# A change to a kernel

A Trainium2 kernel in raw Bass. Each change is traced through the code before it is run; then its result is given, and at the end why.

## The inputs

From the reference program:

~~~python
kernel_name = 'mk_perceiver_d2_seqx_r4_cd0ff4'
~~~

The reference program's inputs, by name, type and shape:

~~~text
x: float32 [8, 64, 256]
ctx_1024: float32 [8, 1601, 256]
L0_xattn_Wq: float32 [256, 256]
L0_xattn_bq: float32 [256]
L0_xattn_Wk: float32 [256, 256]
L0_xattn_bk: float32 [256]
L0_xattn_Wv: float32 [256, 256]
L0_xattn_bv: float32 [256]
L0_xattn_Wo: float32 [256, 256]
L0_xattn_bo: float32 [256]
L0_attn_Wq: float32 [256, 256]
L0_attn_Wk: float32 [256, 256]
L0_attn_Wv: float32 [256, 256]
L0_attn_Wo: float32 [256, 256]
L0_attn_lambda_q1: float32 [16]
L0_attn_lambda_k1: float32 [16]
L0_attn_lambda_q2: float32 [16]
L0_attn_lambda_k2: float32 [16]
L0_attn_ln_w: float32 [32]
L0_attn_ln_b: float32 [32]
L0_ffn_Wr: float32 [256, 8]
L0_ffn_W1: float32 [8, 256, 1024]
L0_ffn_b1: float32 [8, 1024]
L0_ffn_W2: float32 [8, 1024, 256]
L0_ffn_b2: float32 [8, 256]
L1_xattn_w_sim: float32 [768]
L1_xattn_b_sim: float32 [1]
L1_xattn_W_qv: float32 [1024, 256]
L1_xattn_b_qv: float32 [256]
L1_attn_qK: float32 [256, 256]
L1_attn_qV: float32 [256, 256]
L1_attn_kK: float32 [256, 256]
L1_attn_kV: float32 [256, 256]
L1_attn_vK: float32 [256, 256]
L1_attn_vV: float32 [256, 256]
L1_attn_pK: float32 [256, 256]
L1_attn_pV: float32 [256, 256]
L1_attn_fK: float32 [1024, 256]
L1_attn_fV: float32 [1024, 256]
L1_ffn_w_gate: float32 [704, 256]
L1_ffn_w_up: float32 [704, 256]
L1_ffn_w_down: float32 [256, 704]
~~~

## The kernel

This version passes the check below. Parts that the changes do not touch are left out, as marked.

~~~python
import math
from contextlib import ExitStack
import numpy as np
import concourse.bass as bass
from concourse import mybir
F32 = mybir.dt.float32
BF16 = mybir.dt.bfloat16
ALU = mybir.AluOpType
ACT = mybir.ActivationFunctionType
AXX = mybir.AxisListType.X
B, S, D = 8, 64, 256
SC = 1601
P = 128
TILES = B * S // P
# ... lines 15 to 79 left out
def cross_attention(nc, ctx, sb, sem, io, X, consts, ccol, bf_ident, half_neg):
    st = ExitStack()
    tile = lambda name, shape, dt=F32: st.enter_context(nc.sbuf_tensor(name, shape, dt))
    bank = lambda name: st.enter_context(nc.psum_tensor(name, [P, 512], F32))
# ... lines 84 to 121 left out
    hT = out_space[:, TILES * D:2 * TILES * D].rearrange("p (c n) -> p c n", c=2)
# ... lines 123 to 156 left out
    with nc.Block() as block:
# ... lines 158 to 247 left out
        def _(act):
# ... lines 249 to 255 left out
            def leading_part(t, idx):
# ... lines 257 to 262 left out
                if idx < 4:
                    a, w = KCOLS[idx]
                    half = (t.k + 1) % 2
                    nc.scalar.activation(K_hi[:, a:a + w], f_bank[idx % 3][:, 0:w], ACT.Identity,
                                         bias=bqk[:, 1, half:half + 1]).then_inc(hi_done, 1)
# ... lines 268 to 291 left out
        def _(dve):
            own = [0]
# ... lines 294 to 366 left out
            def step(t):
# ... lines 368 to 374 left out
                for c in range(NCH):
# ... lines 376 to 405 left out
                    if c == 11 and n >= 2:
                        dve.wait_ge(ex2_written, t.lin(1, -1))
                        dve.wait_ge(oT_free, t.lin(16, -16))
                        for g in range(2):
                            q = 2 * t.parity2 + g
                            nc.vector.tensor_scalar(oT[:, g, :], m_bank[1][0:S, g * S:(g + 1) * S],
                                                    bv[:, q:q + 1], None, ALU.add).then_inc(oT_ready, 1)
            run_steps(dve, step)
            for t in range(TILES):
                dve.wait_ge(out_written, t + 1)
                dve.wait_ge(xb_done, TILES)
                nc.vector.tensor_tensor(X[:, t, :], X[:, t, :], f_bank[t % 3][:, 0:D], ALU.add).then_inc(x_done, 1)
# ... lines 418 to 588 left out
class Stage:
    def __init__(self, nc, name, semaphores, side="left"):
        self.nc, self.name, self.stack, self.semaphores, self.side = nc, name, ExitStack(), semaphores, side
    def tile(self, name, shape, dt=F32):
        return self.stack.enter_context(self.nc.sbuf_tensor(f"{self.name}_{name}", shape, dt, side=self.side))
    def banks(self, name, n, dt=F32):
        return self.stack.enter_context(self.nc.psum_tensor(f"{self.name}_{name}", [P, n, 512], dt))
    def sem(self, name):
        return self.semaphores.take(f"{self.name}_{name}")
    def part(self, name):
        return Stage(self.nc, name, self.semaphores, self.side)
    def close(self):
        self.stack.close()
# ... lines 602 to 605 left out
class Own:
    def __init__(self, eng, sem):
        self.eng, self.sem, self.n = eng, sem, 0
    def __call__(self, ins):
        self.n += 1
        ins.then_inc(self.sem, 1)
        self.eng.wait_ge(self.sem, self.n)
def normalized(w, name, X, h, hT, ident, half_neg, before=None, load=None, also=None):
# ... lines 614 to 617 left out
def normalize_block(nc, s, X, h, hT, ident, half_neg, before, load, also):
# ... lines 619 to 621 left out
    bank = s.banks("T", 2)
    own, var_ready, rstd_ready, h_ready = s.sem("own"), s.sem("var_ready"), s.sem("rstd_ready"), s.sem("h_ready")
    t_written, copied = s.sem("t_written"), s.sem("copied")
    with nc.Block() as block:
        @block.vector
        def _(dve):
# ... lines 628 to 634 left out
            nc.vector.tensor_scalar(rstd[:, :], mv[:, :, 1], EPS, None, ALU.add).then_inc(var_ready, 1)
# ... lines 636 to 642 left out
            nc.vector.tensor_copy(hT[:, 0, :], bank[:, 0, :]).then_inc(copied, 1)
        if load is not None:
            @block.sync
            def _(sp):
                load(sp)
        @block.gpsimd
        def _(pool):
            if before is not None:
                before.zero(pool)
            pool.wait_ge(var_ready, 1)
            nc.gpsimd.tensor_tensor(rstd[:, :], rstd[:, :], half_neg[:, 0:TILES], ALU.pow).then_inc(rstd_ready, 1)
            if also is not None:
                pool.wait_ge(rstd_ready, 1)
                also(pool)
# ... lines 657 to 659 left out
        def _(pe):
            for kc in range(2):
                for t in range(TILES):
                    if kc == 0:
                        pe.wait_ge(h_ready, t + 1)
                    last = nc.tensor.transpose(bank[:, kc, t * P:(t + 1) * P], h[:, t, kc * P:(kc + 1) * P], ident)
                last.then_inc(t_written, 1)
        @block.scalar
        def _(act):
            act.wait_ge(t_written, 2)
            nc.scalar.activation(hT[:, 1, :], bank[:, 1, :], ACT.Copy).then_inc(copied, 1)
def transposed(w, name, src, dst, n, ident):
    nc = w.nc
    s = w.part(name)
    bank = s.banks("T", 4)
    t_written, copied = s.sem("t_written"), [s.sem("copied_v"), s.sem("copied_s")]
    with nc.Block() as block:
        @block.tensor
        def _(pe):
            for j in range(n):
                if j >= 4:
                    pe.wait_ge(copied[j % 2], j // 2 - 1)
                for t in range(TILES):
                    last = nc.tensor.transpose(bank[:, j % 4, t * P:(t + 1) * P], src[:, t, j * P:(j + 1) * P], ident)
                last.then_inc(t_written, 1)
        @block.vector
        def _(dve):
            for j in range(0, n, 2):
                dve.wait_ge(t_written, j + 1)
                nc.vector.tensor_copy(dst[:, j, :], bank[:, j % 4, :]).then_inc(copied[0], 1)
        @block.scalar
        def _(act):
            for j in range(1, n, 2):
                act.wait_ge(t_written, j + 1)
                nc.scalar.activation(dst[:, j, :], bank[:, j % 4, :], ACT.Copy).then_inc(copied[1], 1)
    s.close()
def memory_products(w, name, hT, jobs, ident, scale, loaded):
# ... lines 697 to 700 left out
    AHEAD = 2 if nb == 1 else 1
    R = AHEAD + 1
# ... lines 703 to 711 left out
    own, S_written, max_ready, exp_done = s.sem("own"), s.sem("S_written"), s.sem("max_ready"), s.sem("exp_done")
# ... lines 713 to 715 left out
    for _, job in units:
        fills.append(fills[-1] + -(-job[2] // 512))
    with nc.Block() as block:
        @block.tensor
        def _(pe):
            def scores(u):
                t, (KT, V, n, out) = units[u]
                if u >= R:
                    pe.wait_ge(exp_done, u + 1 - R)
# ... lines 725 to 760 left out
        def _(dve):
            link = Own(dve, own)
            def maxima(u):
# ... lines 764 to 768 left out
                nc.vector.tensor_scalar(neg[u % R][:, :], top[u % R][:, :], -scale, None, ALU.mult).then_inc(max_ready, 1)
            def result(u):
# ... lines 771 to 779 left out
                else:
                    nc.vector.scalar_tensor_tensor(out=dst, in0=src, scalar=inv[u % 2][:, 0:1], in1=plus,
                                                   op0=ALU.mult, op1=ALU.add).then_inc(O_read, 1)
# ... lines 783 to 797 left out
        def _(act):
            for u, (t, (KT, V, n, out)) in enumerate(units):
                act.wait_ge(max_ready, u + 1)
                if u >= R:
                    act.wait_ge(O_read, u + 1 - R)
                w = min(n, 512)
                src = S_bank[:, (u % R) * nb:(u % R) * nb + -(-n // 512), 0:w]
                nc.scalar.activation(prob[u % R][:, 0:n].rearrange("p (a b) -> p a b", b=w), src, ACT.Exp,
                                     bias=neg[u % R][:, 0:1], scale=scale, accum_out=total[u % R][:, :]).then_inc(exp_done, 1)
    s.close()
def small_attention(w, name, QK, V, after, vd, per, q_scale, causal, head_mask, ident, load=None):
    nc = w.nc
    s = w.part(name)
    G = 16
# ... lines 812 to 824 left out
    own, q_written, q_copied, kB_ready = s.sem("own"), s.sem("q_written"), s.sem("q_copied"), s.sem("kB_ready")
    zeroed, S_written, S_read, diff_ready, exp_done = (
        s.sem(n) for n in ("zeroed", "S_written", "S_read", "diff_ready", "exp_done"))
# ... lines 828 to 830 left out
    with nc.Block() as block:
        if load is not None:
            @block.sync
            def _(sp):
                load(sp)
# ... lines 836 to 942 left out
        def _(act):
            def queries(t):
# ... lines 945 to 950 left out
                nc.scalar.activation(kT[t % 2][:, :, :].rearrange("p a b -> p (a b)"), q_bank[:, t % 2, 2 * P:4 * P],
                                     ACT.Copy).then_inc(q_copied, 1)
# ... lines 953 to 965 left out
            for t in range(TILES):
# ... lines 967 to 970 left out
                for q in (1, 3):
                    f = 4 * t + q
                    act.wait_ge(T_written, f + 1)
                    nc.scalar.activation(probT[t % 2][:, 4 * q:4 * q + 4, :].rearrange("p a b -> p (a b)"),
                                         T_bank[:, f % 2, :], ACT.Copy).then_inc(T_copied[1], 1)
# ... lines 976 to 1002 left out
class DifferentialNorm:
# ... lines 1004 to 1018 left out
    def start(self, dve, link):
# ... lines 1020 to 1022 left out
        nc.vector.tensor_reduce(self.dots[:, :], self.prod[:, :, :], AXX, ALU.add).then_inc(self.dots_ready, 1)
# ... lines 1024 to 1031 left out
    def tile(self, link, t, src, read):
        nc = self.nc
        halves = lambda a: a.rearrange("p (a g) -> p a g", a=2)
        wide = lambda a: halves(a).unsqueeze(3).to_broadcast([P, 2, 4, 32])
        heads = lambda a: a[:, t, :, :].rearrange("p (a g) d -> p a g d", a=2)
        o1, o2 = self.o1[:, t, :, :], self.o2[:, t, :, :]
        link(nc.vector.reciprocal(halves(self.inv[:, t, :]), src[:, :, :, 32]))
        link(nc.vector.tensor_scalar(self.inv[:, t, 1::2], self.inv[:, t, 1::2], self.lam[:, 0:1], None, ALU.mult))
        nc.vector.tensor_tensor(heads(self.o1), src[:, :, 0::2, 0:32], wide(self.inv[:, t, 0::2]), ALU.mult)
        nc.vector.tensor_tensor(heads(self.o2), src[:, :, 1::2, 0:32], wide(self.inv[:, t, 1::2]), ALU.mult).then_inc(read, 1)
        link.eng.wait_ge(read, t + 1)
        link(nc.vector.tensor_tensor(o1, o1, o2, ALU.subtract))
        link(nc.vector.tensor_tensor(o2, o1, o1, ALU.mult))
        link(nc.vector.tensor_reduce(self.ms[:, t, :], o2, AXX, ALU.add))
        nc.vector.tensor_scalar(self.ms[:, t, :], self.ms[:, t, :], 1.0 / 32, 1e-8, ALU.mult, ALU.add).then_inc(self.ms_ready, 1)
# ... lines 1047 to 1071 left out
    def tile(self, link, t, src, read):
        halves = lambda a: a.rearrange("p (a g) -> p a g", a=2)
        link(self.nc.vector.reciprocal(halves(self.inv[:, t, :]), src[:, :, :, 16]))
        self.nc.vector.tensor_tensor(self.o[:, t, :].rearrange("p (a g d) -> p a g d", a=2, d=16), src[:, :, :, 0:16],
                                     halves(self.inv[:, t, :]).unsqueeze(3).to_broadcast([P, 2, 8, 16]),
                                     ALU.mult).then_inc(read, 1)
def differential_attention(nc, w, X, c, before, prefetch):
# ... lines 1079 to 1082 left out
    hT = w.tile("hT", [P, 2, 512])
    QK = w.tile("QK", [P, TILES, 512])
    V = w.tile("V", [P, TILES, 8, 33])
    after = DifferentialNorm(w, c)
    normalized(w, "da_n", X, h, hT, c.ident, c.half_neg, before, w.load)
    s = w.part("da_p")
    qk_bank, v_bank = s.banks("qk", 2), s.banks("v", 2)
    turned = [s.tile(f"turned{n}", [P, 32, HD]) for n in range(2)]
    qk_written, v_written, turned_ready, qk_ready, v_copied, ones = (
        s.sem(n) for n in ("qk_written", "v_written", "turned_ready", "qk_ready", "v_copied", "ones"))
    with nc.Block() as block:
        @block.tensor
        def _(pe):
            pe.wait_ge(w_in, 64)
            for t in range(TILES):
                if t >= 2:
                    pe.wait_ge(turned_ready, 3 * (t - 1))
                for kc in range(2):
                    last = nc.tensor.matmul(qk_bank[:, t % 2, :], hT[:, kc, t * P:(t + 1) * P], Wqk[:, kc, :],
# ... lines 1102 to 1105 left out
                for kc in range(2):
                    last = nc.tensor.matmul(v_bank[:, t % 2, 0:D], hT[:, kc, t * P:(t + 1) * P], Wv[:, kc, :],
# ... lines 1108 to 1110 left out
        def _(dve):
            for t in range(TILES):
                dve.wait_ge(qk_written, t + 1)
                if t >= 2:
                    dve.wait_ge(qk_ready, t - 1)
                src = qk_bank[:, t % 2, :].rearrange("p (g d) -> p g d", d=HD)
                cos = c.cos.unsqueeze(1).to_broadcast([P, 32, HD])
                nc.vector.tensor_tensor(QK[:, t, :].rearrange("p (g d) -> p g d", d=HD), src, cos,
                                        ALU.mult).then_inc(turned_ready, 1)
                for e in range(2):
                    sin = c.sin[:, e::2].unsqueeze(1).to_broadcast([P, 32, HD // 2])
                    nc.vector.tensor_tensor(turned[t % 2][:, :, e::2], src[:, :, 1 - e::2], sin,
                                            ALU.mult).then_inc(turned_ready, 1)
        @block.gpsimd
        def _(pool):
            nc.gpsimd.memset(V[:, :, :, 32:33], 1.0).then_inc(ones, 1)
            for t in range(TILES):
                pool.wait_ge(turned_ready, 3 * t + 3)
                nc.gpsimd.tensor_tensor(QK[:, t, :], QK[:, t, :], turned[t % 2][:, :, :].rearrange("p g d -> p (g d)"),
                                        ALU.add).then_inc(qk_ready, 1)
        @block.scalar
        def _(act):
            for t in range(TILES):
                act.wait_ge(v_written, t + 1)
                nc.scalar.activation(V[:, t, :, 0:32], v_bank[:, t % 2, 0:D].rearrange("p (h d) -> p h d", d=32),
                                     ACT.Copy).then_inc(v_copied, 1)
    s.close()
    small_attention(w, "da_a", QK, V, after, 32, 2, HD ** -0.25, None, c.head, c.ident, prefetch)
    s = w.part("da_o")
    oT = s.tile("oT", [P, 2, 512])
    bank = s.banks("T", 2)
    y_bank = s.banks("y", 2)
    t_written, oT_ready, y_written, y_added = (s.sem(n) for n in ("t_written", "oT_ready", "y_written", "y_added"))
    with nc.Block() as block:
        @block.vector
        def _(dve):
            dve.wait_ge(t_written, 1)
            nc.vector.tensor_copy(oT[:, 0, :], bank[:, 0, :]).then_inc(oT_ready, 1)
            for t in range(TILES):
                dve.wait_ge(y_written, t + 1)
                nc.vector.tensor_tensor(X[:, t, :], X[:, t, :], y_bank[:, t % 2, 0:D], ALU.add).then_inc(y_added, 1)
        @block.scalar
        def _(act):
            act.wait_ge(t_written, 2)
            nc.scalar.activation(oT[:, 1, :], bank[:, 1, :], ACT.Copy).then_inc(oT_ready, 1)
        @block.tensor
        def _(pe):
# ... lines 1158 to 1164 left out
            for t in range(TILES):
                if t >= 2:
                    pe.wait_ge(y_added, t - 1)
                for kc in range(2):
                    last = nc.tensor.matmul(y_bank[:, t % 2, 0:D], oT[:, kc, t * P:(t + 1) * P], Wo[:, kc, :],
                                            start=(kc == 0), stop=(kc == 1))
                last.then_inc(y_written, 1)
    s.close()
    w.close()
# ... lines 1174 to 1184 left out
def parameter_attention(nc, w, X, c, before):
# ... lines 1186 to 1188 left out
    hT = w.tile("hT", [P, 2, 512])
# ... lines 1190 to 1192 left out
    x2 = w.tile("x2", [P, TILES, D])
    xin = w.tile("xin", [P, TILES, D])
    normalized(w, "pa_i", X, xin, None, c.ident, c.half_neg, before)
    ones, both = w.sem("ones"), w.sem("both")
    def set_ones(pool):
        nc.gpsimd.memset(V[:, :, :, 16:17], 1.0).then_inc(ones, 1)
    normalized(w, "pa_n", xin, h, hT, c.ident, c.half_neg, also=set_ones)
    def to_v(t):
        return V[:, t, :, 0:16], None
    memory_products(w, "pa_m", hT, [
        (KT["q"], VV["q"], D, lambda t: (QK[:, t, 0:D], None)),
        (KT["k"], VV["k"], D, lambda t: (QK[:, t, D:2 * D], None)),
        (KT["v"], VV["v"], D, to_v)], c.ident, D ** -0.5, [mem_in[n] for n in "qkv"])
    small_attention(w, "pa_a", QK, V, Divided(w, o), 16, 1, HD ** -0.5, c.causal, c.head, c.ident)
    transposed(w, "pa_t", o, hT, 2, c.ident)
    memory_products(w, "pa_q", hT, [(KT["p"], VV["p"], D, lambda t: (x2[:, t, :], xin[:, t, :]))], c.ident, D ** -0.5, [mem_in["p"]])
    def add_inputs(pool):
        nc.gpsimd.tensor_tensor(o[:, :, :], x2[:, :, :], X[:, :, :], ALU.add).then_inc(both, 1)
    normalized(w, "pa_r", x2, h, hT, c.ident, c.half_neg, also=add_inputs)
    memory_products(w, "pa_f", hT, [(KT["f"], VV["f"], 1024, lambda t: (X[:, t, :], o[:, t, :]))], c.ident, D ** -0.5, [mem_in["f"]])
# ... lines 1213 to 1219 stand in the diff
    w.b1 = w.tile("b1", [P, E, NCHUNK])
    w.b2 = w.tile("b2", [P, E, D])
    w.W1 = [w.tile(f"w1_{n}", [P, 2, DI]) for n in range(EXPERT_RING)]
    w.W2 = [w.tile(f"w2_{n}", [P, NCHUNK, D]) for n in range(EXPERT_RING)]
    w.w1_in = [w.sem(f"w1_in{n}") for n in range(EXPERT_RING)]
    w.w2_in = [w.sem(f"w2_in{n}") for n in range(EXPERT_RING)]
    w.small_in = w.sem("small_in")
    def load_expert(sp, e):
        r = e % EXPERT_RING
        sp.dma_start(w.W1[r][:, :, :], chunks(io["L0_ffn_W1"][e])).then_inc(w.w1_in[r], 16)
        sp.dma_start(w.W2[r][:, :, :], chunks(io["L0_ffn_W2"][e])).then_inc(w.w2_in[r], 16)
    def load(sp):
        sp.dma_start(w.Wr[:, :, :], chunks(io["L0_ffn_Wr"])).then_inc(w.small_in, 16)
        with nc.allow_non_contiguous_dma("one bias per partition"):
            for e in range(E):
                sp.dma_start(w.b1[:, e, :], io["L0_ffn_b1"][e].rearrange("(c p) -> p c", p=P)).then_inc(w.small_in, 16)
        sp.dma_start(w.b2[:, :, :].rearrange("p e d -> p (e d)"),
                     one_row(io["L0_ffn_b2"].rearrange("e d -> (e d)")).to_broadcast([P, E * D])).then_inc(w.small_in, 16)
        for e in range(EXPERT_RING):
            load_expert(sp, e)
    w.load, w.load_expert = load, load_expert
    return w
def experts(nc, w, X, c, before, prefetch, spare_work):
    Wr, b1, b2, W1, W2 = w.Wr, w.b1, w.b2, w.W1, w.W2
    w1_in, w2_in, small_in = w.w1_in, w.w2_in, w.small_in
    h = w.tile("h", [P, TILES, D])
    hT = w.tile("hT", [P, 2, 512])
    sm = w.tile("sm", [P, TILES, E])
    all_sm = w.tile("all_sm", [P, E, 512])
# ... lines 1249 to 1277 stand in the diff
            for e in range(E):
                if e >= 2:
                    pe.wait_ge(spread, e - 1)
                for t in range(TILES):
                    last = nc.tensor.transpose(b_bank[:, e % 2, t * P:(t + 1) * P], sm[:, t, e:e + 1].to_broadcast([P, P]),
# ... lines 1283 to 1313 stand in the diff
            dve.wait_ge(ex_ready, 1)
            link(nc.vector.tensor_reduce(den[:, :], ex[:, :, :], AXX, ALU.add))
            link(nc.vector.reciprocal(den[:, :], den[:, :]))
            nc.vector.tensor_tensor(sm[:, :, :], ex[:, :, :], den[:, :].unsqueeze(2).to_broadcast([P, TILES, E]),
                                    ALU.mult).then_inc(sm_ready, 1)
# ... lines 1319 to 1339 stand in the diff
                last.then_inc(pick_ready, 1)
            compare(0)
            for e in range(E):
# ... lines 1343 to 1348 stand in the diff
        @block.scalar
        def _(act):
            act.wait_ge(diff_ready, 1)
            nc.scalar.activation(ex[:, :, :], ex[:, :, :], ACT.Exp).then_inc(ex_ready, 1)
# ... lines 1353 to 1460 stand in the diff
MT = 32
def similarity_weights(nc, io, side):
    w = Stage(nc, "sa", Semaphores(nc), side)
    w.wsim = w.tile("wsim", [P, 3, 2])
    w.bsim = w.tile("bsim", [P, 1])
    w.Wqv = w.tile("wqv", [P, 8, D])
    w.bqv = w.tile("bqv", [P, D])
    w.ctxb = [w.tile(f"ctx{n}", [P, NCH, D]) for n in range(CTX_AHEAD)]
    w.small_in, w.wqv_in = w.sem("small_in"), w.sem("wqv_in")
    w.ctx_in = [w.sem(f"ctx_in{n}") for n in range(CTX_RING)]
    def load_ctx(sp, b):
        src, r = io["ctx_1024"][b], b % CTX_RING
        sp.dma_start(w.ctxb[r][:, 0:NCH - 1, :], chunks(src[0:SC - TAIL, :])).then_inc(w.ctx_in[r], 16)
        sp.dma_start(w.ctxb[r][0:TAIL, NCH - 1, :], src[SC - TAIL:SC, :]).then_inc(w.ctx_in[r], 16)
    def load(sp):
        with nc.allow_non_contiguous_dma("one weight per partition"):
            for n in range(3):
                sp.dma_start(w.wsim[:, n, :], io["L1_xattn_w_sim"][n * D:(n + 1) * D].rearrange("(c p) -> p c", p=P)
                             ).then_inc(w.small_in, 16)
        sp.dma_start(w.bsim[:, :], one_row(io["L1_xattn_b_sim"]).to_broadcast([P, 1])).then_inc(w.small_in, 16)
# ... lines 1481 to 1486 left out
def similarity_attention(nc, w, X, c, before, prefetch):
# ... lines 1488 to 1491 left out
    hT = w.tile("hT", [P, 2, 512])
# ... lines 1493 to 1497 left out
    normalized(w, "sa_n", X, h, hT, c.ident, c.half_neg, before, load_more)
    s = w.part("sa_s")
    T_bank = s.banks("T", 2)
    S_bank = s.banks("S", 4)
    O_bank = s.banks("O", 1)
    M_bank = s.banks("M", 1)
# ... lines 1504 to 1521 left out
    own, hw_ready, T_written, T_copied_v, T_copied_s, S_written, S_read, max_ready, exp_done = (
        s.sem(n) for n in ("own", "hw_ready", "T_written", "T_copied_v", "T_copied_s", "S_written", "S_read", "max_ready", "exp_done"))
    P_written, P_copied, O_written, hq_ready, c_written, cadd_ready = (
        s.sem(n) for n in ("P_written", "P_copied", "O_written", "hq_ready", "c_written", "cadd_ready"))
    mr, mt_written, md, me, mb, mback, battr, blk_ready, bar_written = (
        s.sem(n) for n in ("mr", "mt_written", "md", "me", "mb", "mback", "battr", "blk_ready", "bar_written"))
# ... lines 1528 to 1530 left out
    def schedule(t):
# ... lines 1532 to 1535 left out
        return [(kind, n) for kind, n in order if kind != "T" or t + 1 < TILES]
    def next_group(t, n):
        return 2 * t + 2 + n // NT, n % NT
    with nc.Block() as block:
        @block.sync
        def _(sp):
            for b in range(CTX_RING, B):
                sp.wait_ge(O_written, (b - CTX_RING) // 2 + 1)
                load_ctx(sp, b)
            prefetch(sp)
        @block.tensor
        def _(pe):
# ... lines 1548 to 1559 left out
            def scores(t):
# ... lines 1561 to 1563 left out
                for n, (a, wd) in enumerate(KCOLS):
                    if t >= 1:
                        pe.wait_ge(exp_done, 4 * (t - 1) + n + 1)
                    for kc in range(2):
                        for b in range(2):
                            last = nc.tensor.matmul(S_bank[b * S:(b + 1) * S, n, 0:wd],
                                                    hw[:, kc, t * P + b * S:t * P + (b + 1) * S], cT[b][:, kc, a:a + wd],
                                                    start=(kc == 0), stop=(kc == 1), skip_group_check=True)
# ... lines 1572 to 1582 left out
            def values(t, g):
# ... lines 1584 to 1587 left out
                for cc in range(c0, c0 + m):
                    wd = width(cc)
                    for b in range(2):
                        last = nc.tensor.matmul(O_bank[b * S:(b + 1) * S, 0, 0:D], probT[0:wd, cc, b * S:(b + 1) * S],
                                                ctxb[(2 * t + b) % CTX_RING][0:wd, cc, :], start=(cc == 0),
                                                stop=(cc == NCH - 1), skip_group_check=True)
# ... lines 1594 to 1596 left out
            for t in range(TILES):
                for kc in range(2):
                    last = nc.tensor.matmul(M_bank[:, 0, t:t + 1], hT[:, kc, t * P:(t + 1) * P], wsim[:, 0, kc:kc + 1],
                                            start=(kc == 0), stop=(kc == 1))
            last.then_inc(c_written, 1)
# ... lines 1602 to 1624 left out
        def _(dve):
# ... lines 1626 to 1628 left out
            for kc in range(2):
                nc.vector.tensor_scalar(hw[:, kc, :], hT[:, kc, :], wsim[:, 2, kc:kc + 1], wsim[:, 1, kc:kc + 1],
                                        ALU.mult, ALU.add).then_inc(hw_ready, 1)
            dve.wait_ge(c_written, 1)
            nc.vector.tensor_scalar(cadd[:, :], M_bank[:, 0, 0:TILES], bsim[:, 0:1], None, ALU.add).then_inc(cadd_ready, 1)
# ... lines 1634 to 1671 left out
            nc.vector.tensor_tensor(row_max[:, 0:TILES], row_max[:, 0:TILES], cadd[:, :], ALU.add).then_inc(mr, 1)
# ... lines 1673 to 1694 left out
        def _(act):
            def copy_ctx(b, g):
# ... lines 1697 to 1701 left out
                nc.scalar.activation(cT[b % 2][:, half, c0 * P:c0 * P + wd], T_bank[:, g % 2, 0:wd],
                                     ACT.Copy).then_inc(T_copied_s, 1)
# ... lines 1704 to 1725 left out
    y_bank = y.banks("y", 2)
    y_written, y_added, xb_ready = y.sem("written"), y.sem("added"), y.sem("xb_ready")
    with nc.Block() as block:
        @block.tensor
        def _(pe):
            pe.wait_ge(wqv_in, 32)
            for t in range(TILES):
                if t >= 2:
                    pe.wait_ge(y_added, t - 1)
                for j in range(8):
                    src = hT[:, j, t * P:(t + 1) * P] if j < 2 else featT[:, j - 2, t * P:(t + 1) * P]
                    last = nc.tensor.matmul(y_bank[:, t % 2, 0:D], src, Wqv[:, j, :], start=(j == 0), stop=(j == 7))
                last.then_inc(y_written, 1)
        @block.gpsimd
        def _(pool):
            pool.wait_ge(wqv_in, 32)
            for t in range(TILES):
                nc.gpsimd.tensor_tensor(X[:, t, :], X[:, t, :], bqv[:, :], ALU.add).then_inc(xb_ready, 1)
        @block.vector
        def _(dve):
            dve.wait_ge(xb_ready, TILES)
            for t in range(TILES):
                dve.wait_ge(y_written, t + 1)
                nc.vector.tensor_tensor(X[:, t, :], X[:, t, :], y_bank[:, t % 2, 0:D], ALU.add).then_inc(y_added, 1)
# ... lines 1750 to 1772 left out
        link(nc.vector.tensor_reduce(scale, blocks(src), AXX, ALU.max, apply_absolute_value=True))
# ... lines 1774 to 1781 left out
        v, magic, scale, _ = self.parts(n)
# ... lines 1783 to 1793 left out
def feed_forward_weights(nc, io, side):
# ... lines 1795 to 1806 left out
    def quantize(tile, n, loaded, count):
        def part(link):
            link.eng.wait_ge(loaded, count)
            cols = tile[:, :, :].rearrange("p a b -> p (a b)")[:, n * DF:(n + 1) * DF]
            link(w.quantizer.run(link, cols, cols, DF))
# ... lines 1812 to 1816 left out
def fp4_feed_forward(nc, w, X, c, before):
# ... lines 1818 to 1821 left out
    hT = w.tile("hT", [P, 2, 512])
# ... lines 1823 to 1826 left out
    y_bank = s.banks("y", 2)
# ... lines 1828 to 1834 left out
    own, x_quant, t_written, t_copied = (s.sem(n) for n in ("own", "x_quant", "t_written", "t_copied"))
    rounded, pool_own = s.sem("rounded"), s.sem("pool_own")
    gu_written, silu_done, gated, h_quant, y_written, y_added = (
        s.sem(n) for n in ("gu_written", "silu_done", "gated", "h_quant", "y_written", "y_added"))
    fills = []
    for c0 in range(0, GU_CH, 4):
        for kc in range(2):
# ... lines 1842 to 1848 left out
    for kc in range(2):
# ... lines 1850 to 1852 left out
    with nc.Block() as block:
        @block.vector
        def _(dve):
# ... lines 1856 to 1874 left out
            for t in range(TILES):
                dve.wait_ge(y_written, t + 1)
                nc.vector.tensor_tensor(X[:, t, :], X[:, t, :], y_bank[:, t % 2, 0:D], ALU.add).then_inc(y_added, 1)
        @block.gpsimd
        def _(pool):
            link = Own(pool, pool_own)
            for t in range(TILES - 1):
                pool.wait_ge(rounded, t + 1)
                if t >= 2:
                    pool.wait_ge(t_written, first_h + H_FILLS * (t - 1))
                hidden_q[t % 2].scaled(nc.gpsimd, link, hq[t % 2][:, :], DF).then_inc(h_quant, 1)
                pool.wait_ge(h_quant, t + 1)
        @block.tensor
        def _(pe):
# ... lines 1889 to 1912 left out
            def outputs(t):
                pe.wait_ge(t_copied, first_h + 2 * t + 2)
                if t >= 2:
                    pe.wait_ge(y_added, t - 1)
                for j in range(DF_CH):
                    wd = min(P, DF - j * P)
                    last = nc.tensor.matmul(y_bank[:, t % 2, 0:D], hqT[t % 2][0:wd, j, :], downT[0:wd, j, :],
                                            start=(j == 0), stop=(j == DF_CH - 1))
                last.then_inc(y_written, 1)
# ... lines 1922 to 1936 left out
        def _(act):
# ... lines 1938 to 1943 left out
            for f, (is_x, parts, wd, dst) in enumerate(fills):
                act.wait_ge(t_written, f + 1)
                nc.scalar.activation(dst, T_bank[0:wd, f % 2, 0:len(parts) * P], ACT.Copy).then_inc(t_copied, 1)
            silu(0)
            silu(1)
            for t in range(TILES):
# ... lines 1950 to 1953 left out
                if t >= 2:
                    act.wait_ge(y_written, t - 1)
                nc.scalar.activation(hqT[t % 2][:, 0:4, :].rearrange("p a b -> p (a b)"), T_bank[:, f % 2, :],
                                     ACT.Copy).then_inc(t_copied, 1)
                act.wait_ge(t_written, f + 2)
                nc.scalar.activation(hqT[t % 2][:, 4, :], T_bank[:, (f + 1) % 2, 0:P], ACT.Copy)
                nc.scalar.activation(hqT[t % 2][0:REST, 5, :], T_bank[0:REST, (f + 1) % 2, P:2 * P], ACT.Copy).then_inc(t_copied, 1)
# ... lines 1961 to 1970 left out
        self.same_batch, self.after = block("same_batch"), block("after")
        self.slot_col, self.slot_row = block("slot_col"), block("slot_row")
def perceiver_layers(nc, io):
    _, columns = shape_tables()
    ctx = ExitStack()
    sb = lambda name, shape, dt=F32: ctx.enter_context(nc.sbuf_tensor(name, shape, dt))
    sem = lambda name: ctx.enter_context(nc.semaphore(name))
    X = sb("X", [P, TILES, D])
# ... lines 1979 to 1982 left out
    cross_attention(nc, ctx, sb, sem, io, X, early, columns, bf_ident, half_neg)
# ... lines 1984 to 1993 left out
    experts(nc, top_k, X, c, differential.semaphores, similarity.load, feed_forward.quantize)
    parameter = parameter_weights(nc, io, "right")
    similarity_attention(nc, similarity, X, c, top_k.semaphores, parameter.load)
    parameter_attention(nc, parameter, X, c, similarity.semaphores)
    fp4_feed_forward(nc, feed_forward, X, c, parameter.semaphores)
    with nc.Block() as block:
        @block.sync
        def _(sp):
            sp.dma_start(io["out"].rearrange("b s d -> (b s) d").rearrange("(t p) d -> p t d", p=P),
                         X[:, :, :]).then_inc(stored, 16)
            sp.wait_ge(stored, 16)
# ... lines 2005 to 2026 left out
~~~

## The check

Each version is built for the chip and then run in the instruction-level simulator with its race detector on. The run must end, and the outputs must be finite and agree with the reference within bounds. A version can fail by a data race, a semaphore race, a deadlock, NaN or inf, wrong values, a read of memory that it has not written, or a refusal by the build. The simulator fills memory that was never written with NaN and refuses most reads of bytes that still belong to an earlier tile.

## Change 1, to the kernel above

~~~diff
--- before.py
+++ after.py
@@ -1213,7 +1213,7 @@
     w.close()
 E, DI, CAP = 8, 1024, 128
 NCHUNK = DI // P
-EXPERT_RING = 3
+EXPERT_RING, AHEAD_RING = 3, 3
 def expert_weights(nc, io, side):
     w = Stage(nc, "ex", Semaphores(nc), side)
     w.Wr = w.tile("wr", [P, 2, E])
@@ -1249,29 +1249,101 @@
     pick = w.tile("pick", [P, TILES, E, P])
     put = w.tile("put", [P, E, 512])
     normalized(w, "ex_n", X, h, hT, c.ident, c.half_neg, before)
-    s = w.part("ex_r")
-    l_bank = s.banks("l", 1)
-    b_bank = s.banks("b", 2)
-    r_bank = s.banks("r", 3)
-    c_bank = s.banks("c", 2)
+    s = w.part("ex_e")
+    b_bank = h_bank = s.banks("bh", 2)
+    r_bank = x_bank = s.banks("rx", 2)
+    ly_bank = s.banks("ly", 1)
+    c_bank = s.banks("c", 1)
+    g_bank = s.banks("g", 2)
+    xT = [hT, s.tile("xT", [P, 2, 4 * P])]
+    hid = [s.tile(f"hid{n}", [P, NCHUNK, P]) for n in range(2)]
+    Y = [pick[:, e // 2, 2 * (e % 2):2 * (e % 2) + 2, :].rearrange("p n s -> p (n s)") for e in range(E)]
     top = s.tile("top", [P, TILES])
     ex = s.tile("ex", [P, TILES, E])
     den = s.tile("den", [P, TILES])
-    ahead = [s.tile(f"ahead{n}", [P, TILES, 512], BF16) for n in range(4)]
-    tie = [s.tile(f"tie{n}", [P, TILES, P], BF16) for n in range(4)]
+    ahead = [s.tile(f"ahead{n}", [P, TILES, 512], BF16) for n in range(AHEAD_RING)]
+    tie = [s.tile(f"tie{n}", [P, TILES, P], BF16) for n in range(AHEAD_RING)]
     ones = s.tile("ones", [P, P], BF16)
     rank = s.tile("rank", [P, E, TILES])
     own, ones_set, l_written, diff_ready, ex_ready, sm_ready, b_written, spread = (
         s.sem(n) for n in ("own", "ones_set", "l_written", "diff_ready", "ex_ready", "sm_ready", "b_written", "spread"))
     ahead_ready, r_written, r_copied, c_written, rank_ready, pick_ready = (
         s.sem(n) for n in ("ahead_ready", "r_written", "r_copied", "c_written", "rank_ready", "pick_ready"))
+    g_written, xT_ready, h_written, hid_ready, y_written, y_ready, put_ready, x_written, x_added = (
+        s.sem(n) for n in ("g_written", "xT_ready", "h_written", "hid_ready", "y_written", "y_ready", "put_ready",
+                           "x_written", "x_added"))
+    y_bank = [ly_bank[:, 0, n * D:(n + 1) * D] for n in range(2)]
+    steps = [("R", 0), ("R", 1), ("R", 2), ("R", 3), ("R", 4), ("G", 0), ("G", 1), ("R", 5), ("H", 0), ("H", 1), ("R", 6),
+             ("H", 2), ("H", 3), ("R", 7), ("O", 0), ("O", 1), ("H", 4), ("H", 5), ("G", 2), ("G", 3)]
+    for e in range(3, E):
+        steps += [("H", 2 * e), ("H", 2 * e + 1), ("O", e - 1)]
+    steps += [("O", E - 1)]
     with nc.Block() as block:
+        @block.sync
+        def _(sp):
+            for e in range(EXPERT_RING, E):
+                sp.wait_ge(y_written, e + 1 - EXPERT_RING)
+                w.load_expert(sp, e)
+            prefetch(sp)
         @block.tensor
         def _(pe):
+            def ranks(e):
+                pe.wait_ge(ahead_ready, e + 1)
+                if e >= 2:
+                    pe.wait_ge(r_copied, e - 1)
+                for t in range(TILES):
+                    nc.tensor.matmul(r_bank[:, e % 2, :], ones[:, :], ahead[e % AHEAD_RING][:, t, :], start=(t == 0), stop=False,
+                                     skip_group_check=True)
+                for t in range(TILES):
+                    last = nc.tensor.matmul(r_bank[:, e % 2, t * P:(t + 1) * P], ones[:, :], tie[e % AHEAD_RING][:, t, :],
+                                            start=False, stop=(t == TILES - 1), skip_group_check=True)
+                last.then_inc(r_written, 1)
+                for tt in range(TILES):
+                    column = c_bank[:, 0, e * TILES + tt:e * TILES + tt + 1]
+                    for t in range(TILES):
+                        nc.tensor.matmul(column, ahead[e % AHEAD_RING][:, t, tt * P:(tt + 1) * P], ones[:, 0:1],
+                                         start=(t == 0), stop=False, skip_group_check=True)
+                    last = nc.tensor.matmul(column, tie[e % AHEAD_RING][:, tt, :], ones[:, 0:1],
+                                            start=False, stop=True, skip_group_check=True)
+                last.then_inc(c_written, 1)
+            def gather(f):
+                kc, g = f % 2, f // 2
+                if kc == 0:
+                    pe.wait_ge(pick_ready, 4 * g + 4)
+                if f >= 2:
+                    pe.wait_ge(xT_ready, f - 1)
+                for t in range(TILES):
+                    last = nc.tensor.matmul(g_bank[:, f % 2, :], h[:, t, kc * P:(kc + 1) * P],
+                                            pick[:, t, 4 * g:4 * g + 4, :].rearrange("p e s -> p (e s)"),
+                                            start=(t == 0), stop=(t == TILES - 1))
+                last.then_inc(g_written, 1)
+            def hidden(f):
+                e, q = f // 2, f % 2
+                if f >= 2:
+                    pe.wait_ge(hid_ready, 4 * (f - 1))
+                if q == 0:
+                    pe.wait_ge(w1_in[e % EXPERT_RING], 16 * (e // EXPERT_RING + 1))
+                    if e % 4 == 0:
+                        pe.wait_ge(xT_ready, 2 * (e // 4) + 2)
+                for j in range(4):
+                    for kc in range(2):
+                        last = nc.tensor.matmul(h_bank[:, f % 2, j * P:(j + 1) * P],
+                                                W1[e % EXPERT_RING][:, kc, (4 * q + j) * P:(4 * q + j + 1) * P], xT[e // 4][:, kc, (e % 4) * P:(e % 4 + 1) * P],
+                                                start=(kc == 0), stop=(kc == 1))
+                last.then_inc(h_written, 1)
+            def outputs(e):
+                pe.wait_ge(hid_ready, 8 * e + 8)
+                pe.wait_ge(w2_in[e % EXPERT_RING], 16 * (e // EXPERT_RING + 1))
+                if e >= 2:
+                    pe.wait_ge(y_ready, e - 1)
+                for j in range(NCHUNK):
+                    last = nc.tensor.matmul(y_bank[e % 2], hid[e % 2][:, j, :], W2[e % EXPERT_RING][:, j, :],
+                                            start=(j == 0), stop=(j == NCHUNK - 1))
+                last.then_inc(y_written, 1)
             pe.wait_ge(small_in, 16 * (E + 2))
             for t in range(TILES):
                 for kc in range(2):
-                    last = nc.tensor.matmul(l_bank[:, 0, t * E:(t + 1) * E], hT[:, kc, t * P:(t + 1) * P], Wr[:, kc, :],
+                    last = nc.tensor.matmul(ly_bank[:, 0, t * E:(t + 1) * E], hT[:, kc, t * P:(t + 1) * P], Wr[:, kc, :],
                                             start=(kc == 0), stop=(kc == 1))
             last.then_inc(l_written, 1)
             pe.wait_ge(sm_ready, 1)
@@ -1283,31 +1355,23 @@
                                                c.ident)
                 last.then_inc(b_written, 1)
             pe.wait_ge(ones_set, 1)
-            for e in range(E):
-                pe.wait_ge(ahead_ready, e + 1)
-                if e >= 3:
-                    pe.wait_ge(r_copied, e - 2)
-                for t in range(TILES):
-                    nc.tensor.matmul(r_bank[:, e % 3, :], ones[:, :], ahead[e % 4][:, t, :], start=(t == 0), stop=False,
-                                     skip_group_check=True)
-                for t in range(TILES):
-                    last = nc.tensor.matmul(r_bank[:, e % 3, t * P:(t + 1) * P], ones[:, :], tie[e % 4][:, t, :],
-                                            start=False, stop=(t == TILES - 1), skip_group_check=True)
-                last.then_inc(r_written, 1)
-                if e >= 2:
-                    pe.wait_ge(rank_ready, e - 1)
-                for tt in range(TILES):
-                    for t in range(TILES):
-                        nc.tensor.matmul(c_bank[:, e % 2, tt:tt + 1], ahead[e % 4][:, t, tt * P:(tt + 1) * P],
-                                         ones[:, 0:1], start=(t == 0), stop=False, skip_group_check=True)
-                    last = nc.tensor.matmul(c_bank[:, e % 2, tt:tt + 1], tie[e % 4][:, tt, :], ones[:, 0:1],
-                                            start=False, stop=True, skip_group_check=True)
-                last.then_inc(c_written, 1)
+            pe.wait_ge(spread, E)
+            for kind, n in steps:
+                {"R": ranks, "G": gather, "H": hidden, "O": outputs}[kind](n)
+            pe.wait_ge(y_ready, E)
+            pe.wait_ge(put_ready, E)
+            for t in range(TILES):
+                if t >= 2:
+                    pe.wait_ge(x_added, t - 1)
+                for e in range(E):
+                    last = nc.tensor.matmul(x_bank[:, t % 2, 0:D], put[:, e, t * P:(t + 1) * P], Y[e],
+                                            start=(e == 0), stop=(e == E - 1))
+                last.then_inc(x_written, 1)
         @block.vector
         def _(dve):
             link = Own(dve, own)
             dve.wait_ge(l_written, 1)
-            src = l_bank[:, 0, 0:TILES * E].rearrange("p (t e) -> p t e", e=E)
+            src = ly_bank[:, 0, 0:TILES * E].rearrange("p (t e) -> p t e", e=E)
             link(nc.vector.tensor_reduce(top[:, :], src, AXX, ALU.max))
             nc.vector.tensor_tensor(ex[:, :, :], src, top[:, :].unsqueeze(2).to_broadcast([P, TILES, E]),
                                     ALU.subtract).then_inc(diff_ready, 1)
@@ -1319,21 +1383,21 @@
             dve.wait_ge(sm_ready, 1)
             def compare(e):
                 dve.wait_ge(spread, e + 1)
-                if e >= 4:
-                    dve.wait_ge(c_written, e - 3)
+                if e >= AHEAD_RING:
+                    dve.wait_ge(c_written, e + 1 - AHEAD_RING)
                 for t in range(TILES):
                     a = (t + 1) * P
-                    nc.vector.tensor_scalar(ahead[e % 4][:, t, 0:a], all_sm[:, e, 0:a], sm[:, t, e:e + 1], None, ALU.is_lt)
+                    nc.vector.tensor_scalar(ahead[e % AHEAD_RING][:, t, 0:a], all_sm[:, e, 0:a], sm[:, t, e:e + 1], None, ALU.is_lt)
                     if a < 512:
-                        nc.vector.tensor_scalar(ahead[e % 4][:, t, a:512], all_sm[:, e, a:512], sm[:, t, e:e + 1],
+                        nc.vector.tensor_scalar(ahead[e % AHEAD_RING][:, t, a:512], all_sm[:, e, a:512], sm[:, t, e:e + 1],
                                                 None, ALU.is_le)
-                    last = nc.vector.scalar_tensor_tensor(out=tie[e % 4][:, t, :], in0=all_sm[:, e, a - P:a],
+                    last = nc.vector.scalar_tensor_tensor(out=tie[e % AHEAD_RING][:, t, :], in0=all_sm[:, e, a - P:a],
                                                           scalar=sm[:, t, e:e + 1], in1=c.after,
                                                           op0=ALU.is_equal, op1=ALU.mult)
                 last.then_inc(ahead_ready, 1)
             def picks(e):
                 dve.wait_ge(c_written, e + 1)
-                nc.vector.tensor_copy(rank[:, e, :], c_bank[:, e % 2, 0:TILES]).then_inc(rank_ready, 1)
+                nc.vector.tensor_copy(rank[:, e, :], c_bank[:, 0, e * TILES:(e + 1) * TILES]).then_inc(rank_ready, 1)
                 dve.wait_ge(rank_ready, e + 1)
                 for t in range(TILES):
                     last = nc.vector.tensor_scalar(pick[:, t, e, :], c.slot_row, rank[:, e, t:t + 1], None, ALU.is_equal)
@@ -1343,6 +1407,17 @@
                 if e + 1 < E:
                     compare(e + 1)
                 picks(e)
+            for e in range(E):
+                dve.wait_ge(y_written, e + 1)
+                nc.vector.tensor_tensor(Y[e], y_bank[e % 2], b2[:, e, :], ALU.add).then_inc(y_ready, 1)
+                dve.wait_ge(r_copied, e + 1)
+                nc.vector.scalar_tensor_tensor(out=put[:, e, :], in0=put[:, e, :], scalar=c.slot_col, in1=all_sm[:, e, :],
+                                               op0=ALU.is_equal, op1=ALU.mult).then_inc(put_ready, 1)
+                if e < len(spare_work):
+                    spare_work[e](link)
+            for t in range(TILES):
+                dve.wait_ge(x_written, t + 1)
+                nc.vector.tensor_tensor(X[:, t, :], X[:, t, :], x_bank[:, t % 2, 0:D], ALU.add).then_inc(x_added, 1)
         @block.gpsimd
         def _(pool):
             nc.gpsimd.memset(ones[:, :], 1.0).then_inc(ones_set, 1)
@@ -1353,108 +1428,21 @@
             for e in range(E):
                 act.wait_ge(b_written, e + 1)
                 nc.scalar.activation(all_sm[:, e, :], b_bank[:, e % 2, :], ACT.Copy).then_inc(spread, 1)
-            for e in range(E):
-                act.wait_ge(r_written, e + 1)
-                nc.scalar.activation(put[:, e, :], r_bank[:, e % 3, :], ACT.Copy).then_inc(r_copied, 1)
-    s.close()
-    s = w.part("ex_e")
-    g_bank = s.banks("g", 2)
-    h_bank = s.banks("h", 2)
-    y_bank = s.banks("y", 2)
-    x_bank = s.banks("x", 2)
-    xT = s.tile("xT", [P, 2, E, P])
-    hid = [s.tile(f"hid{n}", [P, NCHUNK, P]) for n in range(2)]
-    Y = s.tile("Y", [P, E, D])
-    own, put_ready = s.sem("own"), s.sem("put_ready")
-    g_written, xT_ready, h_written, hid_ready, y_written, y_ready, x_written, x_added = (
-        s.sem(n) for n in ("g_written", "xT_ready", "h_written", "hid_ready", "y_written", "y_ready", "x_written", "x_added"))
-    with nc.Block() as block:
-        @block.sync
-        def _(sp):
-            for e in range(EXPERT_RING, E):
-                sp.wait_ge(y_written, e + 1 - EXPERT_RING)
-                w.load_expert(sp, e)
-            prefetch(sp)
-        @block.tensor
-        def _(pe):
-            def gather(f):
-                kc, g = f % 2, f // 2
-                if f >= 2:
-                    pe.wait_ge(xT_ready, f - 1)
-                for t in range(TILES):
-                    last = nc.tensor.matmul(g_bank[:, f % 2, :], h[:, t, kc * P:(kc + 1) * P],
-                                            pick[:, t, 4 * g:4 * g + 4, :].rearrange("p e s -> p (e s)"),
-                                            start=(t == 0), stop=(t == TILES - 1))
-                last.then_inc(g_written, 1)
-            def hidden(e, q):
-                f = 2 * e + q
-                if f >= 2:
-                    pe.wait_ge(hid_ready, 4 * (f - 1))
-                if q == 0:
-                    pe.wait_ge(w1_in[e % EXPERT_RING], 16 * (e // EXPERT_RING + 1))
-                for j in range(4):
-                    for kc in range(2):
-                        last = nc.tensor.matmul(h_bank[:, f % 2, j * P:(j + 1) * P],
-                                                W1[e % EXPERT_RING][:, kc, (4 * q + j) * P:(4 * q + j + 1) * P], xT[:, kc, e, :],
-                                                start=(kc == 0), stop=(kc == 1))
-                last.then_inc(h_written, 1)
-            def outputs(e):
-                pe.wait_ge(hid_ready, 8 * e + 8)
-                pe.wait_ge(w2_in[e % EXPERT_RING], 16 * (e // EXPERT_RING + 1))
-                if e >= 2:
-                    pe.wait_ge(y_ready, e - 1)
-                for j in range(NCHUNK):
-                    last = nc.tensor.matmul(y_bank[:, e % 2, 0:D], hid[e % 2][:, j, :], W2[e % EXPERT_RING][:, j, :],
-                                            start=(j == 0), stop=(j == NCHUNK - 1))
-                last.then_inc(y_written, 1)
-            for f in range(4):
-                gather(f)
-            pe.wait_ge(xT_ready, 2)
-            hidden(0, 0)
-            hidden(0, 1)
-            for e in range(E):
-                if e + 1 < E:
-                    if e + 1 == 4:
-                        pe.wait_ge(xT_ready, 4)
-                    hidden(e + 1, 0)
-                    hidden(e + 1, 1)
-                outputs(e)
-            pe.wait_ge(y_ready, E)
-            pe.wait_ge(put_ready, E)
-            for t in range(TILES):
-                if t >= 2:
-                    pe.wait_ge(x_added, t - 1)
-                for e in range(E):
-                    last = nc.tensor.matmul(x_bank[:, t % 2, 0:D], put[:, e, t * P:(t + 1) * P], Y[:, e, :],
-                                            start=(e == 0), stop=(e == E - 1))
-                last.then_inc(x_written, 1)
-        @block.vector
-        def _(dve):
-            link = Own(dve, own)
-            for f in range(4):
-                dve.wait_ge(g_written, f + 1)
-                nc.vector.tensor_copy(xT[:, f % 2, 4 * (f // 2):4 * (f // 2) + 4, :].rearrange("p e s -> p (e s)"),
-                                      g_bank[:, f % 2, :]).then_inc(xT_ready, 1)
-            for e in range(E):
-                dve.wait_ge(y_written, e + 1)
-                nc.vector.tensor_tensor(Y[:, e, :], y_bank[:, e % 2, 0:D], b2[:, e, :], ALU.add).then_inc(y_ready, 1)
-                nc.vector.scalar_tensor_tensor(out=put[:, e, :], in0=put[:, e, :], scalar=c.slot_col, in1=all_sm[:, e, :],
-                                               op0=ALU.is_equal, op1=ALU.mult).then_inc(put_ready, 1)
-                if e < len(spare_work):
-                    spare_work[e](link)
-            for t in range(TILES):
-                dve.wait_ge(x_written, t + 1)
-                nc.vector.tensor_tensor(X[:, t, :], X[:, t, :], x_bank[:, t % 2, 0:D], ALU.add).then_inc(x_added, 1)
-        @block.scalar
-        def _(act):
-            for f in range(2 * E):
-                e, q = f // 2, f % 2
-                act.wait_ge(h_written, f + 1)
-                if e >= 2:
-                    act.wait_ge(y_written, e - 1)
-                for j in range(4):
-                    nc.scalar.activation(hid[e % 2][:, 4 * q + j, :], h_bank[:, f % 2, j * P:(j + 1) * P], ACT.Gelu,
-                                         bias=b1[:, e, 4 * q + j:4 * q + j + 1]).then_inc(hid_ready, 1)
+            for kind, n in steps:
+                if kind == "R":
+                    act.wait_ge(r_written, n + 1)
+                    nc.scalar.activation(put[:, n, :], r_bank[:, n % 2, :], ACT.Copy).then_inc(r_copied, 1)
+                if kind == "G":
+                    act.wait_ge(g_written, n + 1)
+                    nc.scalar.activation(xT[n // 2][:, n % 2, :], g_bank[:, n % 2, :], ACT.Copy).then_inc(xT_ready, 1)
+                if kind == "H":
+                    e, q = n // 2, n % 2
+                    act.wait_ge(h_written, n + 1)
+                    if e >= 2:
+                        act.wait_ge(y_written, e - 1)
+                    for j in range(4):
+                        nc.scalar.activation(hid[e % 2][:, 4 * q + j, :], h_bank[:, n % 2, j * P:(j + 1) * P], ACT.Gelu,
+                                             bias=b1[:, e, 4 * q + j:4 * q + j + 1]).then_inc(hid_ready, 1)
     s.close()
     w.close()
 CTX_RING, CTX_AHEAD = 4, 2
~~~

### Trace

1. The hunks, in order.
- Hunk 1: adds `AHEAD_RING = 3`.
- Hunk 2: merges `ex_r` and `ex_e` into one block. PSUM: `bh` (2, shared by `b_bank` and `h_bank`), `rx` (2, shared by `r_bank` and `x_bank`), `ly` (1, logits and both halves of `y_bank`), `c` (1), `g` (2). `xT[0]` is `hT`; `Y[e]` aliases `pick`; `ahead` and `tie` become rings of 3; `steps` interleaves R, G, H, O on TensorE.
- Hunk 3: TensorE waits `spread >= E`, runs `steps`, then the scatter into `x_bank`.
- Hunk 4: `compare` uses the ring of 3; `picks` reads `c_bank[:, 0, e*TILES:(e+1)*TILES]`.
- Hunk 5: VectorE gains the `Y`, `put` and `X` loops.
- Hunk 6: ScalarE follows `steps`; the second block and its boundary go.

2. Space. PSUM: 2+2+1+1+2 = 8 banks, the full count. SBUF: one ring slot fewer, but `xT[1]` (4 KiB) and `hid` (2 × 4 KiB) now live beside `ahead` (12 KiB) and `tie` (3 KiB). That is about 27 KiB against the old `ex_e` of 8+8+8 = 24 KiB. The total cannot be formed from the printed lines.

3. `c_bank` in one bank. The old `pe.wait_ge(rank_ready, e - 1)` is gone. `ranks(e)` writes columns 4e..4e+3; `picks(e)` reads them after `c_written >= e+1`. Is `ranks(1)` ordered after `picks(0)`'s copy? VectorE order is `compare(0)`, `compare(1)`, `picks(0)`. `ranks(1)` waits only `ahead_ready >= 2`, raised by `compare(1)`, before `picks(0)`. So TensorE writes columns 4..7 while VectorE may read columns 0..3, all 128 partitions, same bank. The Trainium skill, "PSUM — Partial Sum Buffer", states that two engines on one bank and quadrant collide even at disjoint columns. Nothing orders these two accesses. The same holds for each e: `ranks(e+1)` needs `compare(e+1)`, which precedes `picks(e)`. The `start=True` of later columns clears bits only, and each column's group is closed before the next begins, so the values are unharmed by flags.

4. `ly_bank`, logits against y. The logits are read before `sm_ready`; TensorE waits `sm_ready >= 1` before anything later. `diff_ready` leads through `ex_ready` to `sm_ready`, so the first y write follows the logit reads. Closed.

5. `y_bank[0]` and `y_bank[1]` are columns 0..255 and 256..511 of one bank. `steps` holds `("O", 0), ("O", 1)` back to back. `outputs(1)` waits `hid_ready >= 16` and `w2_in[1]`; the `y_ready` wait starts only at e >= 2. VectorE reads `y_bank[0]` after `y_written >= 1`. No semaphore orders that read against the matmuls of `outputs(1)` into the other half of the bank. For e = 2, `y_ready >= 1` covers only `Y[0]`, while `Y[1]`'s read is free to overlap. A second unordered same-bank pair.

6. `Y[e]` over `pick`. `pick` is [P, TILES, E, P]. `Y[e] = pick[:, e//2, 2*(e%2):2*(e%2)+2, :]`: Y[0] is tile 0, experts 0..1; Y[1] is tile 0, experts 2..3; Y[7] is tile 3, experts 2..3. Only experts 0..3 are covered, read by G0 and G1. `Y[0]` is written after `y_written >= 1`, raised by the last matmul of O0, and the Trainium skill, "TensorE: Matmul & The Clock Gate", states matmuls complete in program order; G0 and G1 come earlier. G2 and G3 read experts 4..7, untouched by `Y`. VectorE's own earlier writes to `pick` are ordered through `pick_ready >= 4` in G0. This alias holds.

7. `xT[0] = hT`. ScalarE writes it after `g_written >= 1`; the router matmuls reading `hT` come earlier on TensorE and complete earlier. `hidden(0)` waits `xT_ready >= 2`, `hidden(8)` waits `xT_ready >= 4`; e = 1..3 and 5..7 follow those waits in program order. `xT_ready` has one incrementer, ScalarE. G2 waits `xT_ready >= 1`, G3 waits 2, freeing banks 0 and 1. No fault here.

8. `bh` bank. `pe.wait_ge(spread, E)` precedes all H steps, so the `all_sm` copies are done. `hidden(f)` waits `hid_ready >= 4(f-1)`: f = 2 needs 4, which is H0's four Gelus on bank 0. Closed.

9. `rx` bank. `ranks(2)` waits `r_copied >= 1` (bank 0), `ranks(7)` waits 6 (R5, bank 1). The scatter waits `put_ready >= 8`, and `put` for e = 7 waits `r_copied >= 8`, so `x_bank` is free of ScalarE reads. The VectorE rewrite of `put[:, e, :]` follows ScalarE's write by that same wait.

10. `ahead` ring. `compare(3)` waits `c_written >= 1`, raised by the last matmul of `ranks(0)`, which reads slot 0; `compare(7)` waits 5, slot 1 of `ranks(4)`. Correct.

11. Deadlock? `ranks(4)` needs `compare(4)`, which needs `c_written >= 2` and follows `picks(2)`. G0 needs `picks(3)`, needing R3, done. R5 needs `compare(5)` after `picks(3)`, `c_written >= 3`. R7 needs `compare(7)`, after `picks(5)`, with R5 done. ScalarE runs the same order: H4 (e = 2) waits `y_written >= 1`, O0 is earlier. `hidden(4)` waits `hid_ready >= 12` and `w1_in[2]`, preloaded. G2 needs `pick_ready >= 8`, R7 done. H6 needs `w1_in[0] >= 32`, loaded after `y_written >= 1`. O2 needs `y_ready >= 1`, reachable after `picks(7)`. O7 needs `hid_ready >= 64` = 16 × 4. No cycle.

12. `hid` and weight reuse. ScalarE rewrites `hid[e%2]` after `y_written >= e-1`, that is O(e-2), its reader. `load_expert(3)` after O0, which follows H0 and H1. `b1` and `b2` loads: `small_in` is waited on by TensorE at 160, and `h_written`, `y_written` carry that to ScalarE and VectorE. `spare_work` lines are left out.

13. Flags. In `h_bank` and `ly_bank` each group opens and closes before the next in that bank; TensorE program order keeps them apart. Values are sound where no collision occurs.

14. Weighing. Aliases, rings, counts and progress close. Two unordered same-bank pairs remain: first met is TensorE's `ranks(1)` write into `c_bank` against VectorE's `tensor_copy(rank[:, 0, :], c_bank[:, 0, 0:4])`, missing on every schedule since the `rank_ready` wait was dropped and both columns share one bank; the `ly` bank pair of step 5 comes later. The bytes are disjoint, so a pass depends on the detector judging by byte rather than bank. An SBUF refusal is possible but less likely. The forecast is a PSUM bank conflict.

Verdict before the run: it fails with a data race (chance of passing: 36 in 100).

### Result

The version failed with a data race.

~~~text
PsumBankConflict: PSUM bank conflict (core 0): DVE READ(ex_e_c) and the earlier PE WRITE(ex_e_c) both use PSUM bank 5, partitions 0-31, and nothing orders them: the earlier instruction is PE instruction #4355 and engine DVE is only synchronized with PE instructions through #4336.
Prior Instruction I-6025 :  PE Matmult out=[dt.float32@ex_e_c_set+6:[[512, 128], [1, 1]]] in=[dt.bfloat16@ex_e_ones_set:[[128, 128], [1, 1]], dt.bfloat16@ex_e_ahead1_set+256:[[2048, 128], [1, 128]]] start_tensor_calc=True stop_tensor_calc=False tile_size=(128, 128) tile_position=(0, 0) 
Current Instruction I-6547 : DVE TensorCopy wait:S[ex_e_c_written]>=1 out=[dt.float32@ex_e_rank_set:[[32, 128], [1, 4]]] in=[dt.float32@ex_e_c_set:[[512, 128], [1, 4]]]  update:S[ex_e_rank_ready]++1
~~~

## Trying a fix

Step 3 of the trace found this fault. `ex_e_c_set+6`, fed by `ahead1`, is the write of `ranks(1)`; DVE, synchronized through #4336, not #4355, copies columns 0..3 in `picks(0)`. A `rank_ready` wait must cover each `picks(e - 1)`. Step 5's pair in `ly_bank` needs the same with `y_ready`.

~~~diff
--- before.py
+++ after.py
@@ -1299,4 +1299,6 @@
                                             start=False, stop=(t == TILES - 1), skip_group_check=True)
                 last.then_inc(r_written, 1)
+                if e >= 1:
+                    pe.wait_ge(rank_ready, e)
                 for tt in range(TILES):
                     column = c_bank[:, 0, e * TILES + tt:e * TILES + tt + 1]
@@ -1335,6 +1337,6 @@
                 pe.wait_ge(hid_ready, 8 * e + 8)
                 pe.wait_ge(w2_in[e % EXPERT_RING], 16 * (e // EXPERT_RING + 1))
-                if e >= 2:
-                    pe.wait_ge(y_ready, e - 1)
+                if e >= 1:
+                    pe.wait_ge(y_ready, e)
                 for j in range(NCHUNK):
                     last = nc.tensor.matmul(y_bank[e % 2], hid[e % 2][:, j, :], W2[e % EXPERT_RING][:, j, :],
~~~

Each column write of `ranks(e)` now follows the copy in `picks(e - 1)`, and each `outputs(e)` follows the read of `Y[e - 1]`. No cycle appears: `compare(e)` precedes `picks(e - 1)`, which needs only `ranks(e - 1)`, and R7 precedes O0. The banks and tiles are unchanged. The remaining risks are a wait inside the left-out `spare_work` and a further hidden fault; the printed counts close, so a pass is likely. Chance of passing: 89 in 100.

The patched version passed the check.

The run confirms both waits together; neither was tested alone, nor on a chip. The patch cures the fault, giving up overlap of these writes with VectorE's reads. "a `rank_ready` wait must cover": a wait for `pick_ready >= e` would order the copy too, while separate banks would first need a free one, and all eight are taken. "the read of `Y[e - 1]`": VectorE reads `y_bank` and writes `Y[e - 1]`. That no cycle appears rested also on the left-out lines of `spare_work`; the run reached its end with them.

## Why change 1 failed

The rule is in the message and in the Trainium skill, "PSUM — Partial Sum Buffer": two engines must be ordered per bank and quadrant, even at disjoint columns. Before the change, banks alternating by `e % 2` kept `ranks(1)` apart from `picks(0)`; the dropped wait under `if e >= 2` protected reuse of a bank. On a chip, an overlap raises `PSUM_COLLISION` and corrupts reads (not run).

The trace in hindsight. Step 3 decided it: it named the pair and the bank-and-quadrant rule, and step 14 ranked it first. One clause of step 14 is false: it lays the missing order of `ranks(1)` against `picks(0)` partly to the dropped `rank_ready` wait, but that wait stood under `if e >= 2` and never ordered this pair; the shared bank alone exposed it.

The result settles two doubts: between two engines in PSUM the detector judges by bank and quadrant, not by byte (step 14), and the version fits in SBUF, since it was built and simulated (step 2, where the total could not be formed). The `ly` conflict of step 5 follows from the code, but no run showed it: the check of the change stopped earlier, and the patched version already had the `y_ready` wait for it. Step 11 found no cycle without the lines of `spare_work`, which step 12 notes are left out; the patched version ran to its end with them.

To carry over. When a change folds a two-bank PSUM ring into columns of one bank, check that each TensorE write to that bank is ordered, by a semaphore or a chain of them, against each VectorE or ScalarE access to it in the same quadrant, including accesses to other columns.
